# A change to a kernel

A Trainium2 kernel in raw Bass. Each change is traced through the code before it is run; then its result is given, and at the end why.

## The inputs

The reference program's inputs, by name, type and shape:

~~~text
x: float32 [2, 1024, 256]
ctx_1024: float32 [2, 64, 256]
mask_Bx1x1xS2_ff0: float32 [2, 1, 1, 64]
L0_attn_fwd_norm: float32 [256]
L0_attn_fwd_inproj: float32 [1024, 256]
L0_attn_fwd_convw: float32 [512, 4]
L0_attn_fwd_convb: float32 [512]
L0_attn_fwd_xproj: float32 [96, 512]
L0_attn_fwd_dtw: float32 [512, 64]
L0_attn_fwd_dtb: float32 [512]
L0_attn_fwd_Alog: float32 [512, 16]
L0_attn_fwd_Dp: float32 [512]
L0_attn_fwd_outproj: float32 [256, 512]
L0_attn_bwd_norm: float32 [256]
L0_attn_bwd_inproj: float32 [1024, 256]
L0_attn_bwd_convw: float32 [512, 4]
L0_attn_bwd_convb: float32 [512]
L0_attn_bwd_xproj: float32 [96, 512]
L0_attn_bwd_dtw: float32 [512, 64]
L0_attn_bwd_dtb: float32 [512]
L0_attn_bwd_Alog: float32 [512, 16]
L0_attn_bwd_Dp: float32 [512]
L0_attn_bwd_outproj: float32 [256, 512]
L0_attn_normf: float32 [256]
L0_xattn_Wq: float32 [256, 256]
L0_xattn_Wk: float32 [256, 256]
L0_xattn_Wv: float32 [256, 256]
L0_xattn_Wo: float32 [256, 256]
L0_ffn_ln1_g: float32 [256]
L0_ffn_ln1_b: float32 [256]
L0_ffn_ln2_g: float32 [256]
L0_ffn_ln2_b: float32 [256]
L0_ffn_w_qkv: float32 [256, 768]
L0_ffn_w_o: float32 [256, 256]
L0_ffn_w_gate: float32 [256, 8]
L0_ffn_w1: float32 [8, 256, 1024]
L0_ffn_b1: float32 [8, 1024]
L0_ffn_w2: float32 [8, 1024, 256]
L0_ffn_b2: float32 [8, 256]
L1_attn_norm_w: float32 [256]
L1_attn_in_proj_w: float32 [1024, 256]
L1_attn_conv_w: float32 [512, 1, 4]
L1_attn_conv_b: float32 [512]
L1_attn_x_proj_w: float32 [48, 512]
L1_attn_dt_proj_w: float32 [512, 16]
L1_attn_dt_proj_b: float32 [512]
L1_attn_A_log: float32 [512, 16]
L1_attn_D: float32 [512]
L1_attn_out_proj_w: float32 [256, 512]
L1_xattn_Wq: float32 [256, 256]
L1_xattn_bq: float32 [256]
L1_xattn_Wk: float32 [256, 256]
L1_xattn_bk: float32 [256]
L1_xattn_Wv: float32 [256, 256]
L1_xattn_bv: float32 [256]
L1_xattn_Wo: float32 [256, 256]
L1_xattn_bo: float32 [256]
L1_ffn_cn_w1: float32 [256, 256]
L1_ffn_cn_b1: float32 [256]
L1_ffn_cn_w2: float32 [256, 128]
L1_ffn_cn_b2: float32 [128]
L1_ffn_cn_w3: float32 [128, 64]
L1_ffn_cn_b3: float32 [64]
L1_ffn_cn_w4: float32 [64, 1]
L1_ffn_cn_b4: float32 [1]
L1_ffn_gc_w1: float32 [256, 128]
L1_ffn_gc_b1: float32 [128]
L1_ffn_gc_w2: float32 [128, 64]
L1_ffn_gc_b2: float32 [64]
L1_ffn_gc_w3: float32 [64, 1]
L1_ffn_gc_b3: float32 [1]
L1_ffn_adaptive_range: float32 [1]
~~~

## The kernel

This version passes the check below. Parts that the changes do not touch are left out, as marked.

~~~python
from contextlib import ExitStack
import concourse.bass as bass
from concourse import mybir
F32 = mybir.dt.float32
BF16 = mybir.dt.bfloat16
ACT = mybir.ActivationFunctionType
ALU = mybir.AluOpType
AX = mybir.AxisListType
P = 128
B, S, D = 2, 1024, 256
T = B * S
KD = D // P
CH = 512
NCH = T // CH
BCH = S // CH
EI = 512
EB = EI // P
NS = 16
# ... lines 19 to 21 left out
EPS = 1e-5
class Core:
    def __init__(self, nc, ctx, dram):
        self.nc, self.ctx, self.dram = nc, ctx, dram
# ... lines 26 to 29 left out
class Scope:
    def __init__(self, core):
        self.core, self.stack = core, ExitStack()
# ... lines 33 to 38 left out
    def __exit__(self, *what):
        self.stack.__exit__(*what)
        core = self.core
        if self.ends:
            for sem in core.cleared:
                core.nc.release_semaphore(sem)
            core.cleared = []
        for sem in self.sems:
            core.nc.gpsimd.sem_clear(sem)
        core.cleared += self.sems
    def sb(self, name, shape, dt=F32):
        return self.stack.enter_context(self.core.nc.sbuf_tensor(self.tag + name, shape, dt))
    def psum(self, name, shape, dt=F32):
        return self.stack.enter_context(self.core.nc.psum_tensor(self.tag + name, shape, dt))
    def sem(self, name):
        self.sems.append(self.core.nc.alloc_semaphore(self.tag + name))
        return self.sems[-1]
    def gather_sem(self, name):
        return self.core.nc.alloc_semaphore(self.tag + name)
# ... lines 58 to 62 left out
def start(core, consts):
    nc = core.nc
    with core.scope() as s:
        ident, ones = consts["ident"], consts["ones"]
        loaded, cleared, made = s.sem("loaded"), s.sem("cleared"), s.sem("made")
# ... lines 68 to 87 left out
def norm(core, consts, src, dst, center, weight=None, bias=None, add_to=None, prefetch=()):
# ... lines 89 to 178 left out
def own(units):
    return units - lent(units)
def mixers(core, consts, xn, res, x, runs, post, source=None):
    dram = core.dram
    CHUNKS = [(r, b, c) for r in range(len(runs)) for b in range(B) for c in range(BCH)]
# ... lines 184 to 186 left out
    with core.scope() as s:
# ... lines 188 to 201 left out
        gate = s.sb("gate", [P, EB, CH])
# ... lines 203 to 214 left out
        rows_d = core.nc.dram_tensor(f"{first}_rows", (2, 2 * NS, CH), F32, kind="Internal").ap()
# ... lines 216 to 233 left out
        product_ready, product_used, y_read, y_ready = (s.sem("product_ready"), s.sem("product_used"),
# ... lines 235 to 240 left out
        def place(kind, g, count):
            for m in range(count):
                tile[kind, g, m] = len(tile)
        for kind, count in (("x", EB), ("conv", EB), ("rows", 1), ("dt", EB)):
# ... lines 245 to 273 left out
        def _(sp):
# ... lines 275 to 277 left out
            def store_rows(g):
                w = tile["rows", g, 0]
                sp.wait_ge(work_free[w % 2], w // 2 + 1)
                sp.dma_start(rows_d[g % 2], xd[BC0:XD, :]).then_inc(stored, 16)
                sp.wait_ge(stored, 16 * (g + 1))
# ... lines 283 to 312 left out
                    reload(tile["gate", g, EB - 1], w_in[:, :, EI:2 * EI], dram[f"{name}_in"][:, :, EI:2 * EI], in_z_loaded)
# ... lines 314 to 321 left out
        def _(pe):
# ... lines 323 to 347 left out
            def conv(g, m, j):
                w, source = tile["conv", g, m], tile["x", g, m]
# ... lines 350 to 357 left out
                w = tile["gate", g, m]
# ... lines 359 to 378 left out
            def steps_of(g, m):
                w, source = tile["dt", g, m], tile["rows", g, 0]
# ... lines 381 to 557 left out
        def _(act):
# ... lines 559 to 600 left out
                w = tile["gate", g, m]
# ... lines 602 to 606 left out
                for w in (tile["gate", g, EB - 2], tile["gate", g, EB - 1]):
                    act.wait_ge(work_free[w % 2], w // 2 + 1)
                act.activation(gate[:], gate[:], ACT.Silu).then_inc(gate_ready, 1)
            def store_rows(g):
                w = tile["rows", g, 0]
                if g:
                    act.wait_ge(stored, 16 * g)
                act.wait_ge(work_ready[w % 2], w // 2 + 1)
                act.activation(xd[:], bank(w)[0:XD], ACT.Copy).then_inc(work_free[w % 2], 1)
# ... lines 616 to 640 left out
            def decay(g, i):
# ... lines 642 to 648 left out
                act.activation(psum[:, unit % SCANS, :], dt[:, g % 2, i // NS, :], ACT.Exp,
                               scale=a_neg[CHUNKS[g][0]][:, i:i + 1]).then_inc(decay_ready, 1)
# ... lines 651 to 717 left out
        def _(pool):
# ... lines 719 to 723 left out
            def scale_res(c):
                pool.wait_ge(xn_ready, c + 1)
                pool.wait_ge(ln_rstd_ready, c + 1)
                for k in range(KD):
                    pool.tensor_tensor(res[:, k, at(c)], res[:, k, at(c)], ln_rstd[c % 2], ALU.mult).then_inc(res_ready, 1)
# ... lines 729 to 748 left out
            def times_gate(g, e):
                pool.wait_ge(y_read, EB * g + e + 1)
                pool.wait_ge(gate_ready, g + 1)
                pool.tensor_tensor(dx[:, g % 2, e, :], dx[:, g % 2, e, :], gate[:, e, :], ALU.mult).then_inc(y_ready, 1)
# ... lines 753 to 814 left out
HD = D // H
SK = 64
QT = S // P
HB = P // HD
PAIRS = H // 2
def cross_attention(core, consts, name, x, causal):
    dram = core.dram
    with core.scope() as s:
# ... lines 823 to 843 left out
        banks = s.psum("banks", [P, 8, CH])
# ... lines 845 to 870 left out
        mixed, summed, den_log, den_ready, o_ready = (s.sem("mixed"), s.sem("summed"), s.sem("den_log"),
# ... lines 872 to 900 left out
        def _(pe):
# ... lines 902 to 1001 left out
            def shift(c, k):
# ... lines 1003 to 1023 left out
            def mix(c, k):
# ... lines 1025 to 1045 left out
                mm.then_inc(summed, 1)
# ... lines 1047 to 1082 left out
        def _(dve):
# ... lines 1084 to 1088 left out
            def scale(c):
# ... lines 1090 to 1093 left out
            def maxima(c, i):
# ... lines 1095 to 1099 left out
                dve.tensor_reduce(nmax[:, i % 2, :].rearrange("p (r h) -> p r h", r=HH),
                                  banks[:, SC:SC + HH, cs].rearrange("p r (h s) -> p r h s", s=SK),
                                  AX.X, ALU.max, negate=True).then_inc(maxed, 1)
# ... lines 1103 to 1109 left out
            def add(c, m):
                dve.wait_ge(out_ready, KD * c + m + 1)
                xs = x[:, m, at(c)]
# ... lines 1113 to 1115 left out
            dve.tensor_copy(ones_pair[:], consts["pair_mask"][:].unsqueeze(2).to_broadcast([P, 2, HD])).then_inc(made, 1)
# ... lines 1117 to 1145 left out
            for b in range(B):
                for j in range(2):
                    last = dve.tensor_scalar(
# ... lines 1149 to 1151 left out
                last.then_inc(vd_ready, 1)
# ... lines 1153 to 1171 left out
        def _(act):
# ... lines 1173 to 1182 left out
            def exp_var(c):
                act.wait_ge(log_ready, c + 1)
                act.activation(rstd[:, c % 2, :], rstd[:, c % 2, :], ACT.Exp, scale=-0.5).then_inc(rstd_ready, 1)
# ... lines 1186 to 1190 left out
            def store_nmax(c):
# ... lines 1192 to 1194 left out
                act.activation(nmax_t[:], banks[:, GB + 2, :], ACT.Copy).then_inc(nmax_ready, 1)
            def exp_scores(c, k):
                b = c // BCH
                for half in range(2):
                    act.wait_ge(shifted, 4 * c + 2 * k + half + 1)
                    if c:
                        act.wait_ge(summed, KD * (c - 1) + k + 1)
                    scores = banks[:, SC + 2 * half:SC + 2 * half + 2, :]
                    to = probs[:, k, 2 * half:2 * half + 2, :]
                    if causal:
                        act.activation(to, scores, ACT.Exp, scale=HD ** -0.5).then_inc(probs_ready, 1)
# ... lines 1206 to 1208 left out
            def invert(c, k):
                act.wait_ge(summed, KD * c + k + 1)
# ... lines 1211 to 1214 left out
                act.activation(rden[:, k, :], rden[:, k, :], ACT.Exp, scale=-1.0).then_inc(den_ready, 1)
# ... lines 1216 to 1249 left out
        def _(pool):
# ... lines 1251 to 1267 left out
            def scale(c):
# ... lines 1269 to 1273 left out
            for c in range(NCH):
# ... lines 1275 to 1282 left out
                if c + 2 < NCH:
                    scale(c + 2)
HH = 4
PARTS = 3
QPARTS, KPARTS = (0, 0, 0, 1, 1, 2), (0, 1, 2, 0, 1, 0)
STACK = len(QPARTS) * HD
VW = 32
SLOTS = 3
WEIGHT_BANKS = (2, 3, 7)
# ... lines 1292 to 1298 stand in the diff
        w_v = s.sb("w_v", [P, KD, D])
        w_o = s.sb("w_o", [P, KD, D])
        late = s.sb("late", [P, 2, P])
        lateb = s.sb("lateb", [P, 2, P], BF16)
# ... lines 1303 to 1317 left out
        banks = s.psum("banks", [P, 8, CH])
# ... lines 1319 to 1335 left out
        scored, exp_done, pv_done, ot_copied = s.sem("scored"), s.sem("exp_done"), s.sem("pv_done"), s.sem("ot_copied")
# ... lines 1337 to 1361 left out
        def _(sp):
            sp.dma_start(lns[:], dram["lns"]).then_inc(lns_loaded, 16)
# ... lines 1364 to 1367 left out
            def store_parts(c):
                sp.wait_ge(split3, 4 * (c + 1))
                for which in range(2):
                    for part in range(PARTS):
                        for k in range(KD):
                            sp.dma_start(
                                qk_d[which, part, k * HB:(k + 1) * HB, :, c * CH:(c + 1) * CH]
                                .rearrange("h e t -> (h e) t"),
                                parts[:, c % 2, part, which * KD + k, :]).then_inc(parts_stored[c % 2], 16)
# ... lines 1377 to 1387 left out
            def store_rows(q):
                sp.wait_ge(row_ready, q + 1)
                for part in range(PARTS):
                    sp.dma_start(stack_q[STACK + part:STACK + part + 1, q % SLOTS, :, :],
                                 row[:, q % 2, part, :]).then_inc(row_stored[q % 2], 16)
# ... lines 1393 to 1406 left out
        def _(pe):
# ... lines 1408 to 1469 left out
            def turn_max(q):
# ... lines 1471 to 1475 left out
                pe.transpose(banks[0:HH * QT, 6, 0:P], umax[:, q % 2, :, :].rearrange("p j t -> p (j t)"),
                             consts["ident"][:]).then_inc(turned, 1)
            def weight_tile(q, u, j):
# ... lines 1479 to 1487 left out
                if i >= len(WEIGHT_BANKS):
                    pe.wait_ge(exp_done, i - len(WEIGHT_BANKS) + 1)
# ... lines 1490 to 1498 left out
            def mix_heads(q, u):
# ... lines 1500 to 1503 left out
                pe.wait_ge(exp_done, q * TILES + (u + 1) * HH)
# ... lines 1505 to 1575 left out
        def _(dve):
# ... lines 1577 to 1601 left out
            def maxima(q, k):
# ... lines 1603 to 1608 left out
                dve.tensor_reduce(to, banks[:, i % 2, 0:w], AX.X, ALU.max).then_inc(max_read, 1)
# ... lines 1610 to 1613 left out
            def store_row(q):
# ... lines 1615 to 1617 left out
                low = banks[0:HH * QT, 6, 0:P]
                dve.tensor_scalar(row[:, q % 2, 0, :], low, -1.0, None, ALU.mult).then_inc(row_split, 1)
# ... lines 1620 to 1627 left out
            def norm_heads(q, half):
# ... lines 1629 to 1634 left out
                dve.tensor_tensor(on[:, t0:t0 + QT // 2, g * HH:(g + 1) * HH, :], m[:, :, :, 0:HD],
                                  rden[:, half].to_broadcast([P, QT // 2, HH, HD]), ALU.mult).then_inc(misc_read, 1)
# ... lines 1637 to 1681 left out
        def _(act):
            def square_x(c):
# ... lines 1684 to 1686 left out
                act.activation(square[:, c % 2, :, :], res[:, :, tok(c)], ACT.Square).then_inc(ln_squared, 1)
            def rstd_of(c):
# ... lines 1689 to 1691 left out
                act.activation(rstd[:, c % 2, 0, :], banks[:, VARS[c], :], ACT.Ln, bias=consts["eps"][:, 1:2],
                               scale=1.0 + EPS).then_inc(h_log, 1)
                act.wait_ge(h_log, c + 1)
                act.activation(rstd[:, c % 2, 0, :], rstd[:, c % 2, 0, :], ACT.Exp, scale=-0.5).then_inc(h_rstd, 1)
# ... lines 1696 to 1700 left out
                act.activation(rstd[:, c % 2, 1, :], rstd[:, c % 2, 1, :], ACT.Exp, scale=-0.5).then_inc(res_rstd, 1)
            def split_qk(c, m):
# ... lines 1703 to 1706 left out
                act.activation(parts[:, c % 2, 0, m, :], banks[:, QK_BANKS[c][m], :], ACT.Copy,
                               scale=HD ** -0.5 if m < KD else 1.0).then_inc(split, 1)
            def cast_rest(c, m):
                i = 4 * c + m
                act.wait_ge(rest_ready, i + 1)
                act.activation(parts[:, c % 2, 1, m, :], rest[:, m % 2, :], ACT.Copy).then_inc(cast, 1)
            def store_v(t):
# ... lines 1714 to 1716 left out
                act.activation(v[:, t, :, 0:HD], banks[:, V_BANKS[t % 2], 0:D].rearrange("p (h e) -> p h e", h=H),
                               ACT.Copy).then_inc(v_free, 1)
# ... lines 1719 to 1737 left out
            def exp_tile(q, u, j):
# ... lines 1739 to 1745 left out
                act.activation(probs[:, u % 2 * HH + j, 0:w], banks[:, WEIGHT_BANKS[i % len(WEIGHT_BANKS)], 0:w], ACT.Exp)\
                   .then_inc(exp_done, 1)
            def copy_out(q, half):
# ... lines 1749 to 1751 left out
                act.activation(ot[:, half, :], banks[:, 4 + half, :], ACT.Copy).then_inc(ot_copied, 1)
# ... lines 1753 to 1761 left out
            for t2 in range(B * QT // 2):
                act.wait_ge(ot_ready, 2 * t2 + 2)
                act.activation(o[:, :, t2 * 2 * P:(t2 + 1) * 2 * P].rearrange("p k (t c) -> p t k c", t=2),
                               banks[:, t2 % 4, :].rearrange("p (t k c) -> p t k c", t=2, k=KD),
                               ACT.Copy).then_inc(ot_stored, 1)
        @block.gpsimd
        def _(pool):
# ... lines 1769 to 1773 left out
            def scale_res(c):
                pool.wait_ge(h_ready, KD * (c + 1))
                pool.wait_ge(res_rstd, c + 1)
# ... lines 1777 to 1783 stand in the diff
                for m in range(4):
                    last_part(c, m)
                scale_res(c)
# ... lines 1787 to 1792 left out
                    pool.wait_ge(ones_made, 1)
                scale_res(c)
NSL = 256
# ... lines 1796 to 1820 stand in the diff
        size_cmp = s.sb("size_cmp", [P, E, E])
# ... lines 1822 to 1836 stand in the diff
        up = banks[:, 0:4, :].rearrange("p b (f t) -> p (b f) t", f=2)
        turned = banks[:, 4:6, :].rearrange("p b (f t) -> p (b f) t", f=2)
        xs_t = banks[:, 4:6, :]
        down = banks[:, 6:8, :]
        lg = banks[:, 6, 0:NT * E].rearrange("p (t e) -> p t e", e=E)
# ... lines 1842 to 1903 stand in the diff
                    pe.wait_ge(ht_ready, t // 2 - 1)
                for k in range(KD):
                    mm = pe.transpose(turned[:, t % 4, k * P:(k + 1) * P], h[:, k, t * P:(t + 1) * P],
                                      consts["ident"][:])
# ... lines 1908 to 1911 left out
            pe.matmul(ranks, ahead[:, 0, :], by_expert, start=True, stop=True)
            pe.matmul(totals, ahead[:, 1, :], by_expert, start=True, stop=True)\
              .then_inc(counted, 1)
            pe.wait_ge(gate_ready, 1)
# ... lines 1916 to 1931 stand in the diff
                pe.wait_ge(w1_loaded[b % 2], (b // 2 + 1) * 16)
                for f in range(FB):
                    if b and f % 2 == 0:
                        pe.wait_ge(hidden_ready, (b - 1) * FB + f + 2)
# ... lines 1936 to 1939 left out
                        mm.then_inc(up_ready, 1)
            def second(b):
                pe.wait_ge(w2_loaded[b % 2], (b // 2 + 1) * 16)
# ... lines 1943 to 1948 stand in the diff
                                       hidden[:, b % 2, f, half * P:(half + 1) * P],
                                       w2[:, b % 2, f * D:(f + 1) * D],
                                       start=(f == 0), stop=(f == FB - 1))
# ... lines 1952 to 1955 left out
            for b in range(NB):
# ... lines 1957 to 1967 left out
            pe.wait_ge(xt_ready, NB)
            for t2 in range(2):
                bias(t2)
            for t in range(NT):
                pe.wait_ge(y_ready, t + 1)
# ... lines 1973 to 1978 left out
                if t % 2 and t + 4 < NT:
                    bias(t // 2 + 2)
        @block.vector
        def _(dve):
            done = [0]
            def link(ins):
                done[0] += 1
                ins.then_inc(step, 1)
# ... lines 1987 to 1992 stand in the diff
            dve.wait_ge(exp_done, 1)
# ... lines 1994 to 2008 stand in the diff
            link(dve.reciprocal(top_inv, top))
            dve.tensor_tensor(gate, kept, wide(top_inv), ALU.mult).then_inc(gate_ready, 1)
            dve.wait_ge(counted, 1)
            running = count.rearrange("p t e -> p (t e)")
            link(dve.tensor_tensor_scan(running, again[:], totals, 0.0, ALU.mult, ALU.add))
            by_tile = running.rearrange("p (e t) -> p e t", e=E)
            dve.tensor_tensor(size_cmp[:], by_tile[:, :, NT - 1:NT].to_broadcast([P, E, E]),
                              sizes[:].unsqueeze(1).to_broadcast([P, E, E]), ALU.is_gt)
# ... lines 2017 to 2022 left out
            link(dve.tensor_tensor(blocks[:, 2, :], blocks[:, 1, :], blocks[:, 0, :], ALU.subtract))
            link(dve.tensor_reduce(owner_f[:].unsqueeze(2), block_cmp[:], AX.X, ALU.add))
            dve.tensor_scalar(owner[:], owner_f[:], E - 1.0, None, ALU.min).then_inc(owner_ready, 1)
            link(dve.tensor_tensor(flat_slot, flat_slot, ranks, ALU.add))
            link(dve.scalar_tensor_tensor(out=slot[:], in0=blocks[:, 2, :].unsqueeze(2).to_broadcast([P, E, NT]),
                                          scalar=float(NSL), in1=slot[:], op0=ALU.mult, op1=ALU.add))
            by_token = slot[:].rearrange("p e t -> p t e")
            for n in range(2):
# ... lines 2031 to 2045 stand in the diff
                    dve.wait_ge(up_ready, (b - 1) * (FB // 2))
                dve.tensor_copy(xt[:, b % 2, :, :], xs_t[:, b % 2, :].rearrange("p (k t) -> p k t", k=KD))\
                   .then_inc(xt_ready, 1)
# ... lines 2049 to 2055 stand in the diff
                keep_columns(b)
# ... lines 2057 to 2074 stand in the diff
                    g = t // 4
                    dve.wait_ge(y_turned, t + 1)
                    xv = x[:, :, g * CH:(g + 1) * CH]
                    dve.tensor_tensor(xv, xv, banks[:, 2 * (g % 2):2 * (g % 2) + 2, :], ALU.add).then_inc(added, 1)
        @block.scalar
        def _(act):
            def load_second(b):
# ... lines 2082 to 2096 stand in the diff
                        act.wait_ge(up_ready, b * (FB // 2) + f // 2 + 1)
                    if f == 0 and b >= 2:
                        act.wait_ge(down_ready, b - 1)
                    act.activation(hidden[:, b % 2, f, :], up[:, f, :], ACT.Gelu_apprx_tanh,
                                   bias=w1[:, b % 2, KD * F + f:KD * F + f + 1]).then_inc(hidden_ready, 1)
# ... lines 2102 to 2125 stand in the diff
    with core.scope() as s:
        w1 = s.sb("w1", [P, KD, D])
        w2 = s.sb("w2", [P, KD, P])
        w3 = s.sb("w3", [P, 64])
# ... lines 2130 to 2148 left out
        loaded, made, step = s.sem("loaded"), s.sem("made"), s.sem("step")
# ... lines 2150 to 2155 left out
        LOADS = ((w1, "c_w1"), (w2, "c_w2"), (w3, "c_w3"), (w4, "c_w4"), (b12, "c_b12"), (b3, "c_b3"),
                 (g1, "g_w1"), (g2, "g_w2"), (gb, "g_b"), (one_each, "c_each"))
        ITEMS = CYCLES * NCH
        def part(n):
            return slice(n % NCH * CH, (n % NCH + 1) * CH)
        @block.sync
        def _(sp):
            for t, key in LOADS:
                sp.dma_start(t[:], dram[key]).then_inc(loaded, 16)
            for c in range(NCH):
                sp.wait_ge(done, c + 1)
                sp.dma_start(out[:, :, part(c)], x[:, :, part(c)]).then_inc(stored, 16)
            sp.wait_ge(stored, 16 * NCH)
        @block.tensor
        def _(pe):
# ... lines 2171 to 2186 left out
            def third(n):
# ... lines 2188 to 2190 left out
                pe.matmul(psum[0:64, 6, :], w3[:], h2[:, part(n)], start=True, stop=True).then_inc(m3, 1)
            def fourth(n):
# ... lines 2193 to 2197 left out
                pe.matmul(psum[:, 7, :], w4b[:, 1, :], h3[:, part(n)], start=True, stop=True).then_inc(m4, 1)
            pe.wait_ge(loaded, 16 * len(LOADS))
            first(0, 0)
            first(0, 1)
            pe.wait_ge(step, 1)
# ... lines 2203 to 2225 left out
        def _(act):
            def store_first(n, m):
                act.wait_ge(m1, n * KD + m + 1)
                act.activation(h1[:, m, part(n)], psum[:, 2 * (n % 2) + m, :], ACT.Gelu, bias=b12[:, m:m + 1]).then_inc(a1, 1)
            def store_second(n):
                act.wait_ge(m2, n + 1)
                act.activation(h2[:, part(n)], psum[:, 4 + n % 2, :], ACT.Gelu, bias=b12[:, 2:3]).then_inc(a2, 1)
            def store_third(n):
                act.wait_ge(m3, n + 1)
                act.activation(h3[:, part(n)], psum[0:64, 6, :], ACT.Gelu, bias=b3[:, 0:1]).then_inc(a3, 1)
            def store_fourth(n):
# ... lines 2237 to 2239 left out
                act.activation(tf[:, part(n)], psum[:, 7, :], ACT.Tanh, bias=one_each[:, 0:1], scale=0.5).then_inc(a4, 1)
            act.preload_act_table_set("gelu_and_others")
            act.wait_ge(loaded, 16 * len(LOADS))
# ... lines 2243 to 2246 left out
            act.activation(gh1[:], psum[:, 7, 0:B], ACT.Gelu, bias=gb[:, 0:1], scale=1.0 / S).then_inc(g_done, 1)
# ... lines 2248 to 2252 left out
            act.activation(gf[:], psum[:, 7, 0:B], ACT.Tanh, bias=one_each[:, 1:2], scale=0.5).then_inc(g_done, 1)
# ... lines 2254 to 2266 left out
        def _(dve):
            count = [1]
            def link(ins):
                count[0] += 1
                ins.then_inc(step, 1)
                dve.wait_ge(step, count[0])
            dve.wait_ge(loaded, 16 * len(LOADS))
            dve.tensor_scalar(one_each[:, 0:2], one_each[:, 0:2], 0.5, None, ALU.mult).then_inc(halved, 1)
            dve.tensor_copy(w4b[:], w4[:].unsqueeze(2).to_broadcast([64, 2, P])).then_inc(made, 1)
            dve.tensor_reduce(mean[:], r[:].rearrange("p k (b t) -> p k b t", b=B), AX.X, ALU.add).then_inc(step, 1)
# ... lines 2277 to 2325 left out
def layout(i):
# ... lines 2327 to 2347 left out
    a["moe_gate"] = rows(i[f + "w_gate"])
    a["moe_w1"] = np.stack([np.concatenate([rows(i[f + "w1"][e]).reshape(P, KD * F), i[f + "b1"][e].reshape(FB, P).T], 1)
                            for e in range(E)])
    a["moe_w2"] = np.stack([rows(i[f + "w2"][e]).reshape(P, FB * D) for e in range(E)])
    a["moe_b2"] = i[f + "b2"]
    a["moe_before"] = np.broadcast_to(np.tril(np.ones((E, E), np.float32), -1), (P, E, E))
    first = (np.arange(E * B * QT) % (B * QT) == 0)
# ... lines 2355 to 2360 stand in the diff
    a["c_w4"] = np.concatenate([i[g + "gc_w3"], i[g + "cn_w4"]], 1)
    a["c_b12"] = np.concatenate([cols(i[g + "cn_b1"], KD), cols(i[g + "cn_b2"], 1)], 1)
    a["c_b3"] = i[g + "cn_b3"][:, None]
    a["g_w1"], a["g_w2"] = rows(i[g + "gc_w1"]), i[g + "gc_w2"]
    gb = np.zeros((P, 2), np.float32)
# ... lines 2366 to 2371 left out
    part = np.arange(P)
    a["head_mask"] = (part[:, None] // HD == np.arange(HB)).astype(np.float32)
    a["pair_mask"] = (part[:, None] // SK == np.arange(2)).astype(np.float32)
    key = np.arange(SK)
# ... lines 2376 to 2384 left out
def program(nc, dram, out, stages=range(6)):
    with ExitStack() as ctx:
        core = Core(nc, ctx, dram)
        def sb(name, shape, dt=F32):
            return ctx.enter_context(nc.sbuf_tensor(name, shape, dt))
        x = sb("x", [P, KD, T])
        consts = {"ident": sb("ident", [P, P]), "ones": sb("ones", [P, P]),
                  "eps": sb("eps", [P, 2]), "one": sb("one", [P, 1]), "norms": sb("norms", [P, 4, KD]), "identb": sb("identb", [P, P], BF16),
                  "head_mask": sb("head_mask", [P, HB]),
                  "pair_mask": sb("pair_mask", [P, 2])}
        norms = consts["norms"]
        start(core, consts)
        if 0 in stages:
            with core.scope() as s:
                res = s.sb("res", [P, KD, T])
                xn = s.sb("xn", [P, KD, T])
                mixers(core, consts, xn, res, x, (("fwd", norms[:, 0, :], 64, False), ("bwd", norms[:, 1, :], 64, True)),
                       norms[:, 2, :], "xT")
        if 1 in stages:
            cross_attention(core, consts, "x0", x, True)
        if 2 in stages:
            with core.scope() as s:
# ... lines 2407 to 2420 stand in the diff
                xn = s.sb("xn", [P, KD, T])
                mixers(core, consts, xn, res, x, (("m1", norms[:, 3, :], 16, False),), None)
        if 4 in stages:
            cross_attention(core, consts, "x1", x, False)
        if 5 in stages:
            with core.scope() as s:
                h = s.sb("h", [P, KD, T])
# ... lines 2428 to 2435 left out
    dram = {k: nc.dram_tensor(f"in_{k}", v.shape, mybir.dt.from_np(v.dtype), kind="ExternalInput").ap()
            for k, v in arrays.items()}
# ... lines 2438 to 2442 left out
~~~

## The check

Each version is built for the chip and then run in the instruction-level simulator with its race detector on. The run must end, and the outputs must be finite and agree with the reference within bounds. A version can fail by a data race, a semaphore race, a deadlock, NaN or inf, wrong values, a read of memory that it has not written, or a refusal by the build. The simulator fills memory that was never written with NaN and refuses most reads of bytes that still belong to an earlier tile.

## Change 1, to the kernel above

~~~diff
--- before.py
+++ after.py
@@ -1292,7 +1292,7 @@
 E = 8
 F = 1024
 FB = F // P
-def self_attention(core, consts, x, h, res, lns, zero):
+def self_attention(core, consts, x, h, res, lns):
     dram = core.dram
     with core.scope() as s:
         w_qk = s.sb("w_qk", [P, KD, 2 * D])
@@ -1777,7 +1777,6 @@
                 for k in range(KD):
                     pool.tensor_tensor(res[:, k, tok(c)], res[:, k, tok(c)], rstd[:, c % 2, 1, :], ALU.mult)\
                         .then_inc(res_ready, 1)
-            pool.memset(zero[:], 0.0)
             pool.memset(v[:, :, :, HD + 1:VW], 0.0).then_inc(pads_made, 1)
             pool.memset(v[:, :, :, HD:HD + 1], 1.0).then_inc(pads_made, 1)
             for c in range(2):
@@ -1796,25 +1795,22 @@
 NB = (2 * T + E * (NSL - 1)) // NSL
 W1ROW = KD * F + FB
 W2ROW = FB * D
-RING = 8
-def experts(core, consts, h, res, x, xs_d, blank):
+NR = NB * NSL // P
+XR = 3
+def experts(core, consts, h, res, x, routing, loaded):
     dram = core.dram
     with core.scope() as s:
         NT = B * QT
-        w_gate = s.sb("w_gate", [P, KD, E])
-        b2 = s.sb("b2", [E, D])
-        before = s.sb("before", [P, E, E])
-        again = s.sb("again", [P, E * NT])
-        sizes = s.sb("sizes", [P, E])
-        order = s.sb("order", [P, NB])
-        ahead = s.sb("ahead", [P, 2, P])
+        NP = 2 * NT
+        w_gate, b2, before, again, sizes, order, ahead, iota, part = (
+            routing[key] for key in ("gate", "b2", "before", "again", "sizes", "order", "ahead", "iota", "part"))
         w1 = s.sb("w1", [P, 2, W1ROW])
         w2 = s.sb("w2", [P, 2, W2ROW])
         small = s.sb("small", [P, 8, NT, E])
         shifted, prob, rank, kept, gate, picked, mask, count = (small[:, n] for n in range(8))
         col = s.sb("col", [P, 5, NT])
         nmax, total, inv, top, top_inv = (col[:, n, :].unsqueeze(2) for n in range(5))
-        pair_cmp = s.sb("pair_cmp", [P, 2, NT, E * E])
+        pair_cmp = s.sb("pair_cmp", [P, NT, E, E])
         slot = s.sb("slot", [P, E, NT])
         blocks = s.sb("blocks", [P, 3, E])
         block_cmp = s.sb("block_cmp", [P, NB, E])
@@ -1822,15 +1818,20 @@
         owner_f = s.sb("owner_f", [P, NB])
         owner = s.sb("owner", [P, NB], mybir.dt.int32)
         place_f = s.sb("place_f", [P, 2, NT])
-        place = s.sb("place", [P, 2, NT], mybir.dt.int32)
+        high, low = s.sb("high", [P, NP]), s.sb("low", [P, NP])
+        low_hot = s.sb("low_hot", [P, NP, P], BF16)
+        high_hot = s.sb("high_hot", [P, NP, 3, NR], BF16)
+        source, empty, shift = s.sb("source", [P, NR]), s.sb("empty", [P, NR]), s.sb("shift", [P, NR])
+        token = s.sb("token", [P, NR], mybir.dt.int32)
+        target = s.sb("target", [P, NR], mybir.dt.int32)
         share = s.sb("share", [P, 2, NT])
         ht = s.sb("ht", [P, NT, D])
         gate_t = s.sb("gate_t", [E, T])
-        xs = s.sb("xs", [P, 2, 2, D])
+        xs = s.sb("xs", [P, XR, 2, D])
         xt = s.sb("xt", [P, 2, KD, NSL])
         hidden = s.sb("hidden", [P, 2, FB, NSL])
         ys = s.sb("ys", [P, 2, 2, D])
-        rows_in = s.sb("rows_in", [P, RING, 2, D])
+        rows_in = s.sb("rows_in", [P, 2, NT, D])
         half_y = s.sb("half_y", [P, 2, D])
         y = s.sb("y", [P, 4, D])
         banks = s.psum("banks", [P, 8, CH])
@@ -1842,62 +1843,64 @@
         ranks = banks[:, 6, NT * E:2 * NT * E]
         totals = banks[:, 6, 2 * NT * E:3 * NT * E]
         flat = banks[0:E, 0:4, :]
-        ys_d = core.nc.dram_tensor("moe_out_rows", (NB * NSL, D), F32, kind="Internal").ap()
-        loaded, step, exp_done, logits_ready = s.sem("loaded"), s.sem("step"), s.sem("exp_done"), s.sem("logits_ready")
+        held = banks[:, 7, 0:3 * NR].rearrange("p (v r) -> p v r", v=3)
+        ht_d = core.nc.dram_tensor("moe_in_rows", (T, D), F32, kind="Internal").ap()
+        ys_d = core.nc.dram_tensor("moe_out_rows", (2 * T + NB * NSL, D), F32, kind="Internal").ap()
+        step, exp_done, logits_ready = s.sem("step"), s.sem("exp_done"), s.sem("logits_ready")
+        logits_made, logits_kept, ht_stored = s.sem("logits_made"), s.sem("logits_kept"), s.sem("ht_stored")
+        high_ready, high_done, low_ready, held_ready = (s.sem("high_ready"), s.sem("high_done"), s.sem("low_ready"),
+                                                        s.sem("held_ready"))
         turned_ready, ht_ready = s.sem("turned_ready"), s.sem("ht_ready")
         mask_ready, counted, gate_ready, flat_ready, gate_stored = (
             s.sem("mask_ready"), s.sem("counted"), s.sem("gate_ready"), s.sem("flat_ready"), s.sem("gate_stored"))
-        owner_ready, place_ready, scattered = s.sem("owner_ready"), s.sem("place_ready"), s.gather_sem("scattered")
+        owner_ready, token_ready, target_ready = s.sem("owner_ready"), s.sem("token_ready"), s.sem("target_ready")
         w1_loaded = [s.sem("w1_loaded0"), s.sem("w1_loaded1")]
         w2_loaded = [s.sem("w2_loaded0"), s.sem("w2_loaded1")]
-        xs_loaded = [s.sem("xs_loaded0"), s.sem("xs_loaded1")]
-        ys_stored = [s.sem("ys_stored0"), s.sem("ys_stored1")]
+        xs_loaded = [s.gather_sem(f"xs_loaded{n}") for n in range(XR)]
+        ys_stored = [s.gather_sem("ys_stored0"), s.gather_sem("ys_stored1")]
         xs_turned, xt_ready, up_ready, hidden_ready = (s.sem("xs_turned"), s.sem("xt_ready"), s.sem("up_ready"),
                                                        s.sem("hidden_ready"))
         down_ready, ys_ready = s.sem("down_ready"), s.sem("ys_ready")
-        gathered = [s.gather_sem(f"gathered{n}") for n in range(RING)]
+        rows_loaded = [s.sem(f"rows_loaded{c}") for c in range(NCH)]
         bias_ready, half_ready, y_ready, y_turned, added = (s.sem("bias_ready"), s.sem("half_ready"), s.sem("y_ready"),
                                                             s.sem("y_turned"), s.sem("added"))
         summed = s.sem("summed")
         block = s.block()
-        LOADS = ((w_gate, "moe_gate"), (b2, "moe_b2"), (before, "moe_before"), (again, "moe_again"),
-                 (sizes, "moe_sizes"), (order, "moe_order"), (ahead, "moe_ahead"))
+        def load_results(engine, n):
+            for parity in range(2):
+                engine.wait_ge(ys_stored[parity], (NB + 1 - parity) // 2 * 32)
+            for c in range(NCH):
+                engine.dma_start(rows_in[:, n, 4 * c:4 * c + 4, :],
+                                 ys_d[n * T + c * CH:n * T + (c + 1) * CH, :].rearrange("(t p) d -> p t d", p=P))\
+                      .then_inc(rows_loaded[c], 16)
         @block.sync
         def _(sp):
-            for t, key in LOADS:
-                sp.dma_start(t[:], dram[key]).then_inc(loaded, 16)
             def load_first(b):
                 e = sp.value_load(owner[0:1, b:b + 1], min_val=0, max_val=E - 1)
                 sp.dma_start(w1[:, b % 2, :], dram["moe_w1"][bass.ds(e, 1), :, :].rearrange("e p w -> (e p) w"))\
                   .then_inc(w1_loaded[b % 2], 16)
-            def load_rows(b):
-                sp.dma_start(xs[:, b % 2, :, :],
-                             xs_d[b * NSL:(b + 1) * NSL, :].rearrange("(s p) d -> p s d", p=P))\
-                  .then_inc(xs_loaded[b % 2], 16)
-            def store_rows(b):
-                sp.wait_ge(ys_ready, b + 1)
-                sp.dma_start(ys_d[b * NSL:(b + 1) * NSL, :].rearrange("(s p) d -> p s d", p=P),
-                             ys[:, b % 2, :, :]).then_inc(ys_stored[b % 2], 16)
+            for c in range(NCH):
+                sp.wait_ge(ht_ready, 2 * c + 2)
+                sp.dma_start(ht_d[c * CH:(c + 1) * CH, :].rearrange("(t p) d -> p t d", p=P), ht[:, 4 * c:4 * c + 4, :])\
+                  .then_inc(ht_stored, 16)
             sp.wait_ge(owner_ready, 1)
             for b in range(2):
                 load_first(b)
-            sp.wait_ge(scattered, 2 * NT * 16)
-            for b in range(2):
-                load_rows(b)
-            for b in range(NB):
-                if b + 2 < NB:
-                    sp.wait_ge(xs_turned, b + 1)
-                    load_rows(b + 2)
-                    sp.wait_ge(hidden_ready, (b + 1) * FB)
-                    load_first(b + 2)
-                store_rows(b)
+            for b in range(NB - 2):
+                sp.wait_ge(hidden_ready, (b + 1) * FB)
+                load_first(b + 2)
+            load_results(sp, 0)
         @block.tensor
         def _(pe):
-            pe.wait_ge(loaded, len(LOADS) * 16)
+            pe.wait_ge(loaded, len(routing) * 16)
+            for c in range(NCH):
+                for k in range(KD):
+                    mm = pe.matmul(flat[:, c, :], w_gate[:, k, :], h[:, k, c * CH:(c + 1) * CH],
+                                   start=(k == 0), stop=(k == KD - 1))
+                mm.then_inc(logits_made, 1)
             for t in range(NT):
-                for k in range(KD):
-                    mm = pe.matmul(lg[:, t, :], h[:, k, t * P:(t + 1) * P], w_gate[:, k, :],
-                                   start=(k == 0), stop=(k == KD - 1))
+                pe.wait_ge(logits_kept, t // 4 + 1)
+                mm = pe.transpose(lg[:, t, :], gate_t[:, t * P:(t + 1) * P], consts["ident"][0:E, 0:E])
             mm.then_inc(logits_ready, 1)
             for t in range(NT):
                 if t >= 4 and t % 2 == 0:
@@ -1916,16 +1919,24 @@
             for t in range(NT):
                 mm = pe.transpose(flat[:, t // 4, t % 4 * P:(t % 4 + 1) * P], gate[:, t, :], consts["ident"][:])
             mm.then_inc(flat_ready, 1)
+            for i in range(NP):
+                if i % 8 == 0:
+                    pe.wait_ge(low_ready, i // 8 + 1)
+                if i == 0:
+                    pe.wait_ge(high_done, 2)
+                mm = pe.matmul(held.rearrange("p v r -> p (v r)"), low_hot[:, i, :],
+                               high_hot[:, i, :, :].rearrange("p v r -> p (v r)"), start=(i == 0), stop=(i == NP - 1))
+            mm.then_inc(held_ready, 1)
             pe.wait_ge(gate_stored, 1)
             pe.wait_ge(ht_ready, NT // 2)
             def turn(b):
-                pe.wait_ge(xs_loaded[b % 2], (b // 2 + 1) * 16)
+                pe.wait_ge(xs_loaded[b % XR], (b // XR + 1) * 32)
                 if b >= 2:
                     pe.wait_ge(xt_ready, b - 1)
                 for k in range(KD):
                     for half in range(2):
                         mm = pe.transpose(xs_t[:, b % 2, k * NSL + half * P:k * NSL + (half + 1) * P],
-                                          xs[:, b % 2, half, k * P:(k + 1) * P], consts["ident"][:])
+                                          xs[:, b % XR, half, k * P:(k + 1) * P], consts["ident"][:])
                 mm.then_inc(xs_turned, 1)
             def first(b):
                 pe.wait_ge(xt_ready, b + 1)
@@ -1943,6 +1954,8 @@
                 pe.wait_ge(hidden_ready, (b + 1) * FB)
                 if b >= 2:
                     pe.wait_ge(ys_ready, b - 1)
+                elif b:
+                    pe.wait_ge(target_ready, 1)
                 for half in range(2):
                     for f in range(FB):
                         mm = pe.matmul(down[:, b % 2, half * D:(half + 1) * D],
@@ -1987,6 +2000,7 @@
                 dve.wait_ge(step, done[0])
             def wide(v):
                 return v.to_broadcast([P, NT, E])
+            dve.memset(pair_cmp[:], 0.0)
             dve.wait_ge(logits_ready, 1)
             link(dve.tensor_reduce(nmax, lg, AX.X, ALU.max, negate=True))
             link(dve.tensor_tensor(shifted, lg, wide(nmax), ALU.add))
@@ -1994,15 +2008,16 @@
             link(dve.tensor_reduce(total, prob, AX.X, ALU.add))
             link(dve.reciprocal(inv, total))
             link(dve.tensor_tensor(prob, prob, wide(inv), ALU.mult))
-            dve.wait_ge(loaded, len(LOADS) * 16)
-            pairs = [pair_cmp[:, n].rearrange("p t (i j) -> p t i j", i=E) for n in range(2)]
-            other = prob.unsqueeze(2).to_broadcast([P, NT, E, E])
-            own = prob.unsqueeze(3).to_broadcast([P, NT, E, E])
-            dve.tensor_tensor(pairs[0], other, own, ALU.is_gt)
-            link(dve.tensor_tensor(pairs[1], other, own, ALU.is_equal))
-            link(dve.tensor_tensor(pairs[1], pairs[1], before[:].unsqueeze(1).to_broadcast([P, NT, E, E]), ALU.mult))
-            link(dve.tensor_tensor(pairs[0], pairs[0], pairs[1], ALU.add))
-            link(dve.tensor_reduce(rank, pairs[0], AX.X, ALU.add))
+            dve.wait_ge(loaded, len(routing) * 16)
+            for i in range(E):
+                own = prob[:, :, i:i + 1]
+                if i:
+                    last = dve.tensor_tensor(pair_cmp[:, :, i, 0:i], prob[:, :, 0:i], own.to_broadcast([P, NT, i]), ALU.is_ge)
+                if i + 1 < E:
+                    last = dve.tensor_tensor(pair_cmp[:, :, i, i + 1:E], prob[:, :, i + 1:E],
+                                             own.to_broadcast([P, NT, E - 1 - i]), ALU.is_gt)
+            link(last)
+            link(dve.tensor_reduce(rank, pair_cmp[:], AX.X, ALU.add))
             dve.tensor_scalar(mask, rank, 1.5, None, ALU.is_lt).then_inc(mask_ready, 1)
             link(dve.scalar_tensor_tensor(out=kept, in0=rank, scalar=1.5, in1=prob, op0=ALU.is_lt, op1=ALU.mult))
             link(dve.tensor_reduce(top, kept, AX.X, ALU.add))
@@ -2031,15 +2046,32 @@
                 link(dve.scalar_tensor_tensor(out=picked, in0=rank, scalar=float(n), in1=by_token,
                                               op0=ALU.is_equal, op1=ALU.mult))
                 link(dve.tensor_reduce(place_f[:, n, :].unsqueeze(2), picked, AX.X, ALU.add))
-                dve.tensor_copy(place[:, n, :], place_f[:, n, :]).then_inc(place_ready, 1)
+            places = place_f[:].rearrange("p n t -> p (n t)")
+            link(dve.tensor_scalar(high[:], places, 1.0 / P, 0.5 / P - 0.5, ALU.mult, ALU.add))
+            link(dve.tensor_scalar(high[:], high[:], 8388608.0, None, ALU.add))
+            link(dve.tensor_scalar(high[:], high[:], -8388608.0, None, ALU.add))
+            link(dve.scalar_tensor_tensor(out=low[:], in0=high[:], scalar=-float(P), in1=places, op0=ALU.mult, op1=ALU.add))
+            dve.tensor_tensor(high_hot[:, :, 0, :], iota[:, 0:NR].unsqueeze(1).to_broadcast([P, NP, NR]),
+                              high[:].unsqueeze(2).to_broadcast([P, NP, NR]), ALU.is_equal).then_inc(high_ready, 1)
+            for i in range(0, NP, 8):
+                dve.tensor_tensor(low_hot[:, i:i + 8, :], iota[:].unsqueeze(1).to_broadcast([P, 8, P]),
+                                  low[:, i:i + 8].unsqueeze(2).to_broadcast([P, 8, P]), ALU.is_equal).then_inc(low_ready, 1)
+            dve.wait_ge(held_ready, 1)
+            link(dve.tensor_copy(source[:], held[:, 1, :]))
+            link(dve.scalar_tensor_tensor(out=source[:], in0=held[:, 2, :], scalar=float(P), in1=source[:],
+                                          op0=ALU.mult, op1=ALU.add))
+            link(dve.tensor_scalar(shift[:], source[:], T - 0.5, -float(T), ALU.is_ge, ALU.mult))
+            link(dve.tensor_tensor(shift[:], shift[:], source[:], ALU.add))
+            dve.tensor_copy(token[:], shift[:]).then_inc(token_ready, 1)
+            link(dve.scalar_tensor_tensor(out=empty[:], in0=held[:, 0, :], scalar=0.5, in1=part[:, 1:1 + NR],
+                                          op0=ALU.is_lt, op1=ALU.mult))
+            link(dve.tensor_tensor(source[:], empty[:], source[:], ALU.add))
+            dve.tensor_copy(target[:], source[:]).then_inc(target_ready, 1)
             dve.wait_ge(gate_ready, 1)
             for n in range(2):
                 link(dve.scalar_tensor_tensor(out=picked, in0=rank, scalar=float(n), in1=gate,
                                               op0=ALU.is_equal, op1=ALU.mult))
                 link(dve.tensor_reduce(share[:, n, :].unsqueeze(2), picked, AX.X, ALU.add))
-            dve.wait_ge(flat_ready, 1)
-            dve.tensor_copy(gate_t[:], flat.rearrange("e c t -> e (c t)")).then_inc(gate_stored, 1)
-            dve.tensor_tensor(x[:], x[:], res[:], ALU.add).then_inc(summed, 1)
             def keep_columns(b):
                 dve.wait_ge(xs_turned, b + 1)
                 if b >= 2:
@@ -2049,7 +2081,7 @@
             def keep_rows(b):
                 dve.wait_ge(down_ready, b + 1)
                 if b >= 2:
-                    dve.wait_ge(ys_stored[b % 2], b // 2 * 16)
+                    dve.wait_ge(ys_stored[b % 2], b // 2 * 32)
                 dve.tensor_copy(ys[:, b % 2, :, :], down[:, b % 2, :].rearrange("p (s d) -> p s d", s=2))\
                    .then_inc(ys_ready, 1)
             for b in range(2):
@@ -2057,18 +2089,21 @@
             for b in range(NB):
                 if b + 2 < NB:
                     keep_columns(b + 2)
+                if 1 <= b <= KD:
+                    dve.tensor_tensor(x[:, b - 1, :], x[:, b - 1, :], res[:, b - 1, :], ALU.add).then_inc(summed, 1)
                 keep_rows(b)
-            dve.wait_ge(summed, 1)
+            dve.wait_ge(summed, KD)
             for t in range(NT):
-                dve.wait_ge(gathered[t % RING], (t // RING + 1) * 32)
+                if t % 4 == 0:
+                    dve.wait_ge(rows_loaded[t // 4], 32)
                 dve.wait_ge(bias_ready, t // 2 + 1)
                 if t >= 4:
                     dve.wait_ge(y_turned, t - 3)
-                dve.scalar_tensor_tensor(out=half_y[:, t % 2, :], in0=rows_in[:, t % RING, 0, :],
+                dve.scalar_tensor_tensor(out=half_y[:, t % 2, :], in0=rows_in[:, 0, t, :],
                                          scalar=share[:, 0, t:t + 1], in1=turned[:, t % 4, :],
                                          op0=ALU.mult, op1=ALU.add).then_inc(half_ready, 1)
                 dve.wait_ge(half_ready, t + 1)
-                dve.scalar_tensor_tensor(out=y[:, t % 4, :], in0=rows_in[:, t % RING, 1, :],
+                dve.scalar_tensor_tensor(out=y[:, t % 4, :], in0=rows_in[:, 1, t, :],
                                          scalar=share[:, 1, t:t + 1], in1=half_y[:, t % 2, :],
                                          op0=ALU.mult, op1=ALU.add).then_inc(y_ready, 1)
                 if t % 4 == 3:
@@ -2082,15 +2117,22 @@
                 e = act.value_load(owner[0:1, b:b + 1], min_val=0, max_val=E - 1)
                 act.dma_start(w2[:, b % 2, :], dram["moe_w2"][bass.ds(e, 1), :, :].rearrange("e p w -> (e p) w"))\
                   .then_inc(w2_loaded[b % 2], 16)
+            for c in range(NCH):
+                act.wait_ge(logits_made, c + 1)
+                act.activation(gate_t[:, c * CH:(c + 1) * CH], flat[:, c, :], ACT.Copy).then_inc(logits_kept, 1)
             act.wait_ge(step, 2)
             act.activation(prob, shifted, ACT.Exp).then_inc(exp_done, 1)
             for t2 in range(NT // 2):
                 act.wait_ge(turned_ready, t2 + 1)
                 act.activation(ht[:, 2 * t2:2 * t2 + 2, :], turned[:, 2 * (t2 % 2):2 * (t2 % 2) + 2, :], ACT.Copy)\
                    .then_inc(ht_ready, 1)
+            act.wait_ge(flat_ready, 1)
+            act.activation(gate_t[:], flat.rearrange("e c t -> e (c t)"), ACT.Copy).then_inc(gate_stored, 1)
             act.wait_ge(owner_ready, 1)
             for b in range(2):
                 load_second(b)
+            act.wait_ge(high_ready, 1)
+            act.activation(high_hot[:, :, 1, :], high_hot[:, :, 0, :], ACT.Copy, scale=part[:, 0:1]).then_inc(high_done, 1)
             for b in range(NB):
                 for f in range(FB):
                     if f % 2 == 0:
@@ -2102,24 +2144,34 @@
                 if 1 <= b < NB - 1:
                     act.wait_ge(down_ready, b)
                     load_second(b + 1)
+            load_results(act, 1)
         @block.gpsimd
         def _(pool):
-            pool.wait_ge(ht_ready, NT // 2)
-            pool.wait_ge(blank, 16)
-            for n in range(2):
-                pool.wait_ge(place_ready, n + 1)
-                for t in range(NT):
-                    pool.indirect_dma_start(out=xs_d, out_offset=bass.IndirectOffsetOnAxis(ap=place[:, n, t:t + 1], axis=0),
-                                            in_=ht[:, t, :], in_offset=None).then_inc(scattered, 16)
-            for b in (NB - 2, NB - 1):
-                pool.wait_ge(ys_stored[b % 2], (b // 2 + 1) * 16)
-            for t in range(NT):
-                if t >= RING:
-                    pool.wait_ge(y_ready, t - RING + 1)
-                for n in range(2):
-                    pool.indirect_dma_start(out=rows_in[:, t % RING, n, :], out_offset=None, in_=ys_d,
-                                            in_offset=bass.IndirectOffsetOnAxis(ap=place[:, n, t:t + 1], axis=0))\
-                        .then_inc(gathered[t % RING], 16)
+            def gather(b):
+                if b >= XR:
+                    pool.wait_ge(xs_turned, b - XR + 1)
+                for half in range(2):
+                    pool.indirect_dma_start(out=xs[:, b % XR, half, :], out_offset=None, in_=ht_d,
+                                            in_offset=bass.IndirectOffsetOnAxis(ap=token[:, 2 * b + half:2 * b + half + 1], axis=0))\
+                        .then_inc(xs_loaded[b % XR], 16)
+            def scatter(b):
+                pool.wait_ge(ys_ready, b + 1)
+                for half in range(2):
+                    pool.indirect_dma_start(out=ys_d,
+                                            out_offset=bass.IndirectOffsetOnAxis(ap=target[:, 2 * b + half:2 * b + half + 1], axis=0),
+                                            in_=ys[:, b % 2, half, :], in_offset=None).then_inc(ys_stored[b % 2], 16)
+            pool.wait_ge(high_ready, 1)
+            pool.tensor_tensor(high_hot[:, :, 2, :], high_hot[:, :, 0, :],
+                               iota[:, 0:NP].unsqueeze(2).to_broadcast([P, NP, NR]), ALU.mult).then_inc(high_done, 1)
+            pool.wait_ge(ht_stored, NCH * 16)
+            pool.wait_ge(token_ready, 1)
+            for b in range(XR):
+                gather(b)
+            pool.wait_ge(target_ready, 1)
+            for b in range(NB):
+                if b + XR < NB:
+                    gather(b + XR)
+                scatter(b)
 def coupling(core, consts, r, x, out):
     dram = core.dram
     CYCLES = 3
@@ -2355,6 +2407,9 @@
     a["moe_again"] = np.broadcast_to(np.where(first, np.float32(0), np.float32(1)), (P, E * B * QT))
     a["moe_sizes"] = np.broadcast_to(np.arange(E, dtype=np.float32) * NSL, (P, E))
     a["moe_order"] = np.broadcast_to(np.arange(NB, dtype=np.float32), (P, NB))
+    a["moe_iota"] = np.broadcast_to(np.arange(P, dtype=np.float32), (P, P))
+    a["moe_part"] = np.concatenate([np.arange(P)[:, None], 2 * T + np.arange(NB * NSL).reshape(NR, P).T],
+                                   1).astype(np.float32)
     a["moe_ahead"] = np.stack([np.triu(np.ones((P, P), np.float32), 1), np.ones((P, P), np.float32)], 1)
     g = "L1_ffn_"
     a["c_w1"], a["c_w2"], a["c_w3"] = rows(i[g + "cn_w1"]), rows(i[g + "cn_w2"]), i[g + "cn_w3"]
@@ -2407,14 +2462,13 @@
                 lns = s.sb("lns", [P, 4, KD])
                 res = s.sb("res", [P, KD, T])
                 h = s.sb("h", [P, KD, T])
-                zero = s.sb("zero", [P, D])
-                self_attention(core, consts, x, h, res, lns, zero)
-                blank = s.sem("blank")
-                rows_d = nc.dram_tensor("moe_in_rows", (NB * NSL, D), F32, kind="Internal").ap()
+                self_attention(core, consts, x, h, res, lns)
+                loaded = s.sem("loaded")
+                routing = {key: s.sb(key, dram["moe_" + key].shape)
+                           for key in ("gate", "b2", "before", "again", "sizes", "order", "ahead", "iota", "part")}
                 norm(core, consts, res, h, True, weight=lns[:, 2, :], bias=lns[:, 3, :],
-                     prefetch=[(rows_d.rearrange("(b p) d -> p b d", p=P),
-                                zero[:].unsqueeze(1).to_broadcast([P, NB * NSL // P, D]), blank)])
-                experts(core, consts, h, res, x, rows_d, blank)
+                     prefetch=[(t[:], dram["moe_" + key], loaded) for key, t in routing.items()])
+                experts(core, consts, h, res, x, routing, loaded)
         if 3 in stages:
             with core.scope() as s:
                 res = s.sb("res", [P, KD, T])
~~~

### Trace

1. The diff in order.
   - `self_attention` loses `zero` and its memset.
   - `NR`, `XR` appear. Seven constants, `iota` and `part` move to `routing`.
   - `pair_cmp` halves. New: `high`, `low`, `low_hot`, `high_hot`, `source`, `token`, `target`. `xs` gets 3 slots and `rows_in` gets 2x16.
   - `held` lies in bank 7. `ht_d` is new and `ys_d` grows by 2T rows.
   - SP stores `ht`, loads w1, then loads results. PE makes logits in `flat`, transposes them, and adds the one-hot matmul.
   - DVE changes the rank compare and derives `high`, `low`, `token`, `target`.
   - ACT copies the logits, scales the hot plane and loads results. Pool gathers from `ht_d` and scatters into `ys_d`.
   - Host arrays `moe_iota`, `moe_part`; prefetch fills `routing`.

2. Constants. T=2048, NT=16, NP=32, NB=6136//256=23, NR=5888/128=46. `held` uses 138 fp32 columns, inside one 512-column bank. `part` has 1+46=47 columns, and `part[:, 1:1 + NR]` ends at 47.

3. Does SBUF hold it? Outside `experts`: x, res and h 49,152; consts about 1,364 (H=16, HD=16); lns 32; routing 64+1024+256+512+32+92+1024+512+188=3,704. That gives 54,252. Inside: w1 16,448, w2 16,384, small 4,096, col 320, pair_cmp 4,096, slot through place_f 1,912, high/low 256, low_hot 8,192, high_hot 8,832, source to target 920, share 128, ht 16,384, gate_t 8,192, xs 6,144, xt 4,096, hidden 16,384, ys 4,096, rows_in 32,768, half_y 2,048, y 4,096. That is 155,792. The total is 210,044 against about 208 KiB (the usable figure of the Trainium skill's SBUF page). At least about 2.8 KB remain, enough for small padding.

4. Who writes `routing` before PE reads it? The prefetch gives nine DMAs of 16 on `loaded`; PE and DVE wait for `len(routing) * 16` = 144. The loop issuing the prefetch is left out, but the tuple order (destination, source, semaphore) matches the old one.

5. Logits path. PE writes `flat[:, c, :]` in banks 0-3 and increments `logits_made`. ACT waits c+1, copies to `gate_t` and increments `logits_kept`. Transposes t=0, 7, 15 wait 1, 2, 4. The gate transposes overwrite banks 0-3 after `logits_kept` reached 4. ACT's second write of `gate_t` waits `flat_ready`, which follows every transpose that read it; matmuls complete in program order by the tensor engine page. Ordered.

6. Rank. For i=0 only the `is_gt` part runs; i=3 gives columns 0:3 `is_ge`, 4:8 `is_gt`; i=7 only `is_ge`. The diagonal is never written there, but `dve.memset(pair_cmp[:], 0.0)` covers it, with several linked DVE instructions in between. Same ranks as before.

7. Counts. Gather b waits `xs_turned` b-2 for b>=3, which frees slot b%3. PE waits (b//3+1)*32 with two increments of 16 each: b=0 32, b=22 256. `ys_stored` at the end: parity 0 12*32, parity 1 11*32. `keep_rows(2)` waits 32. `rows_loaded[c]` receives one DMA from SP and one from ACT, wait 32. No early pass found.

8. Bank 7: could `second(1)` overwrite `held` before DVE reads it? `elif b: pe.wait_ge(target_ready, 1)` stands after both reads. `high_hot` planes 1 and 2 are written by ACT and Pool after `high_ready`, and PE waits `high_done` 2. Pool touches SBUF only.

9. What does the one-hot product compute? For a pair in column i on partition p, `held[low, 1, high]`=p and `held[low, 2, high]`=i. So `source`=p+128i=n*T+token. All factors are below 128 and exact in bf16. This holds if `high` is exactly floor(place/128).

10. Is it? Line one gives place/128-0.49609375. Line two adds 8388608.0, which is 2^23, and stores fp32. For place=200: 1.0664; 2^23+1.0664 rounds to 2^23+1, so high=1, low=72. For place=127: 0.49609 rounds to 0, right. For place=0 the value is -0.49609375, so the sum is 8388607.50390625, just below 2^23, where fp32 spacing is 0.5. It rounds to 8388607.5. Subtracting leaves high=-0.5, not 0.

11. How far does this reach? place=31 gives -0.2539 and rounds to -0.5; place=32 gives -0.2461 and rounds to 0. Places 0 to 31 all get high=-0.5, and low becomes 64+place.

12. Are those places used? `ahead[:, 0]` is the strict upper triangle, so ranks start at 0, and the first non-empty expert starts at block 0. The lines forming the base in 2017-2022 are left out, but blocks of 256 with owners indexed from 0 require base 0. Unless that expert holds fewer than 32 pairs, all 32 places occur; place 0 occurs always.

13. Consequence. `iota[:, 0:NR]` equals -0.5 nowhere, so `high_hot` is all zero for these pairs. `held[0:32, :, 0]` is 0, so token=0 and empty applies: target=4096+slot, a dump row. The real rows n*T+token of these 32 pairs are no target of any scatter. No other instruction writes `ys_d`.

14. Then `load_results` reads all of `ys_d[n*T + c*CH ...]` into `rows_in`, 32 rows of it never written. The simulator leaves NaN there. `scalar_tensor_tensor` multiplies by `share` and adds, giving NaN in `half_y` or `y`, then in x through the turn.

15. Weighing. Semaphores, banks and space close. The rounding fault is certain on every schedule, and first shows as NaN from unwritten rows of `ys_d`. It could instead be reported as an unwritten read, but a filled NaN flowing on is the likelier form. Forecast: NaN.

Verdict before the run: it produces NaN or inf (chance of passing: 6 in 100).

### Result

The version produced NaN or inf.

~~~text
NonfiniteError: moe_out_rows has 3584 nan elements, 2.734375%
~~~

## Trying a fix

Steps 10 to 14 found it: places 0 to 31 get `high` = -0.5, so 32 result rows stay unwritten. The message's 3584 NaN elements are 14 rows of D=256, and 2.734375% makes the accessed part 131072 elements, one `CH`-by-`D` load of `moe_out_rows`.

~~~diff
--- before.py
+++ after.py
@@ -2049,6 +2049,6 @@
             places = place_f[:].rearrange("p n t -> p (n t)")
             link(dve.tensor_scalar(high[:], places, 1.0 / P, 0.5 / P - 0.5, ALU.mult, ALU.add))
-            link(dve.tensor_scalar(high[:], high[:], 8388608.0, None, ALU.add))
-            link(dve.tensor_scalar(high[:], high[:], -8388608.0, None, ALU.add))
+            link(dve.tensor_scalar(high[:], high[:], 12582912.0, None, ALU.add))
+            link(dve.tensor_scalar(high[:], high[:], -12582912.0, None, ALU.add))
             link(dve.scalar_tensor_tensor(out=low[:], in0=high[:], scalar=-float(P), in1=places, op0=ALU.mult, op1=ALU.add))
             dve.tensor_tensor(high_hot[:, :, 0, :], iota[:, 0:NR].unsqueeze(1).to_broadcast([P, NP, NR]),
~~~

With 1.5 times 2^23 both signs of the offset land where fp32 spacing is 1. Place 0 gives 12582911.50390625, which rounds to 12582912, so `high` is 0; place 127 still gives 0 and place 128 gives 1, with no ties. All pairs then get a target row. No count or space changes. What remains is a fault in the final combination or a race that the NaN stop hid, and the printed waits show none. Chance of passing: 90 in 100.

The patched version passed the check.

The run confirms that the new constant cures the fault: every row that `load_results` reads is now written, and the check passed, so no hidden fault showed. It does not confirm the result on a chip, where the patched version was not run. The patch adds no wait and keeps all of the change. The printed code rounds by such a constant nowhere else.

## Why change 1 failed

The rule is fp32 spacing: just below 2^23 it is 0.5, while on both sides of 1.5 * 2^23 it is 1. It rests on arithmetic and the code's constants. Before the change no such rounding existed: the places went to int32 directly, and `store_rows` wrote each block of `ys_d` whole. The Trainium skill's vector engine page gives fp32 internal compute, so a chip would lose the same rows and mix in stale DRAM contents; not run.

The trace in hindsight. The forecast was right. Steps 10 to 13 decided it.

Step 8 is false in "stands after both reads": DVE reads `held` three times, planes 1, 2 and 0, and `target_ready` follows all three, so its conclusion holds.

Step 4 rested on the left-out prefetch loop and step 12 on the left-out block base; the patched version, changed only in the constant, supports both. The result settles step 15's doubt about the form: NaN, named at `moe_out_rows` itself, not in `half_y`, `y` or x, where step 14 carried it. The build and the pass also show that the space of step 3 sufficed.

To carry over. Where a change rounds in fp32 by adding and subtracting a large constant, work the smallest input by hand: with 2^23, a negative value falls where spacing is 0.5 and can stay a half. Then follow an unmatched one-hot index to the rows that it leaves unwritten.
